# A change to a kernel

A Trainium2 kernel in raw Bass. Each change is traced through the code before it is run; then its result is given, and at the end why.

## The inputs

From the reference program:

~~~python
kernel_name = 'mk_vit_tower_d1_tok_img4096_r4_5c1ca8'
~~~

The reference program's inputs, by name, type and shape:

~~~text
x: float32 [64, 128, 64, 2]
L0_tok_log_dt: float32 [128, 2]
L0_tok_Lambda: float32 [64, 2]
L0_attn_Wq: float32 [1024, 1024]
L0_attn_Wk: float32 [1024, 256]
L0_attn_Wv: float32 [1024, 256]
L0_attn_Wo: float32 [1024, 1024]
L0_ffn_A: float32 [8, 16, 1024]
L0_ffn_B: float32 [8, 1024, 16]
L0_ffn_Wr: float32 [8, 1024]
L0_ffn_br: float32 [8]
~~~

## The kernel

This version passes the check below. Parts that the changes do not touch are left out, as marked.

~~~python
from contextlib import ExitStack
import concourse.bass as bass
import numpy as np
from concourse import mybir
f32 = mybir.dt.float32
f16 = mybir.dt.float16
ALU = mybir.AluOpType
ACT = mybir.ActivationFunctionType
AX = mybir.AxisListType
P = 128
NB = 64
T = 128
D = 1024
NS = 64
H, G, HD = 32, 8, 32
HG = H // G
# ... lines 17 to 19 left out
WS = 64.0
INV_WS = 1.0 / WS
LN_EPS = 1e-5
RECIP_EPS = 1e-7
SEG = 32
HALF = D // 2
DIG = HALF // SEG
# ... lines 27 to 32 stand in the diff
QUAD = PAIRS // 2
ZR = 4
SUMMED = (2, 3, 7)
MAGIC = 12582912.0
INV_2PI = 0.15915494309189535
TWO_PI_HI = 6.28125
TWO_PI_LO = 2.0 * float(np.pi) - 6.28125
PI_SAFE = 3.1415925
C_IDENT, C_MASK = 0, 128
# ... lines 42 to 44 left out
def constants():
# ... lines 46 to 48 left out
    inv_freq = (1.0 / np.float32(ROPE_BASE) ** (np.arange(0, HD, 2, dtype=np.float32) / HD)).astype(np.float32)
    freqs = np.arange(T, dtype=np.float32)[:, None] * inv_freq[None]
    cos, sin = np.cos(freqs).astype(np.float64), np.sin(freqs).astype(np.float64)
    for at_c, at_s, s in ((C_QC, C_QS, -INV_WS / np.sqrt(HD)), (C_KC, C_KS, INV_WS)):
        c[:, at_c:at_c + HD] = np.concatenate([cos, cos], 1) * s
        c[:, at_s:at_s + HD] = np.concatenate([-sin, sin], 1) * s
# ... lines 55 to 64 left out
def vit_layer(nc, x, log_dt, lam, wq, wk, wv, wo, fa, fb, wr, br, consts, h0, out):
    with ExitStack() as keep:
        def sbk(name, shape, dt=f32):
            return keep.enter_context(nc.sbuf_tensor(name, shape, dt))
        W = {
            "cst": sbk("cst", [P, C_N]),
            "ident16": sbk("ident16", [P, P], f16),
            "br_all": sbk("br_all", [P, NF]),
            "wq_hi": sbk("wq_hi", [P, KC, D], f16), "wq_lo": sbk("wq_lo", [P, KC, D], f16),
            "wo_hi": sbk("wo_hi", [P, KC, D], f16), "wo_lo": sbk("wo_lo", [P, KC, D], f16),
            "wkv_hi": sbk("wkv_hi", [P, KC, 512], f16), "wkv_lo": sbk("wkv_lo", [P, KC, 512], f16),
            "aw_hi": sbk("aw_hi", [P, KC, AW], f16), "aw_lo": sbk("aw_lo", [P, KC, AW], f16),
            "bm_hi": sbk("bm_hi", [P, D], f16), "bm_lo": sbk("bm_lo", [P, D], f16),
        }
        s4_stage(nc, x, log_dt, lam, wq, wk, wv, wo, fa, fb, wr, br, consts, h0, W)
        layer_stage(nc, h0, out, W)
V_Z, V_X, V_F, N_PRE = 8, 14, 19, 54
def s4_stage(nc, x, log_dt, lam, wq, wk, wv, wo, fa, fb, wr, br, consts, h0, W):
    with ExitStack() as ctx:
        def sb(name, shape, dt=f32):
            return ctx.enter_context(nc.sbuf_tensor(name, shape, dt))
        def sem(name):
            return ctx.enter_context(nc.semaphore(name))
        cst = W["cst"]
        ident = cst[:, C_IDENT:C_IDENT + P]
# ... lines 90 to 130 left out
        hps = [[ctx.enter_context(nc.psum_tensor(f"hps{i}{j}", [P, 512], f32)) for j in range(2)] for i in range(2)]
        xps = [[ctx.enter_context(nc.psum_tensor(f"xps{i}{j}", [P, 512], f32)) for j in range(2)] for i in range(2)]
# ... lines 133 to 158 left out
        h_v = h0.rearrange("c (j s) l -> s c j l", s=2)
# ... lines 160 to 170 left out
        def table(eng, k, j, s, ring):
            return eng.tensor_tensor(
# ... lines 173 to 175 left out
        with nc.Block() as block:
            @block.sync
            def _(sp):
                sp.dma_start(ldt, log_dt.rearrange("t r -> (t r)").partition_broadcast(P)).then_inc(small_in, 16)
                for r in range(2):
                    sp.dma_start(lam_p[r * NS:(r + 1) * NS, :], lam).then_inc(small_in, 16)
                sp.dma_start(cst[:, :], consts).then_inc(small_in, 16)
                sp.dma_start(W["br_all"][:, :], br.partition_broadcast(P)).then_inc(small_in, 16)
                for i in range(2):
                    sp.sem_inc(h_sent[i], 32)
                def load_x(k):
                    for s in range(2):
                        sp.dma_start(xq[64 * s:64 * s + 64, :, :],
                                     x_v[s, :, bass.ds(k * PAIRS, PAIRS), :]).then_inc(x_in, 16)
                def chunk(cc, h, last):
                    k = 2 * cc + h
                    if not last:
                        sp.wait_ge(xd_done, k + 1)
# ... lines 194 to 196 left out
                    for j in range(PAIRS):
                        if j in (0, 2, 4):
                            n = j // 2
                            sp.wait_ge(w_lo, 3 * k + n + 1)
                            ring = (3 * h + n) % 2
                            for at, src in srcs[n]:
                                sp.dma_start(wst[ring][:, at:at + src.shape[1]],
                                             src[rows_, :]).then_inc(w_in[ring], 16)
                        pair = k * PAIRS + j
                        sp.wait_ge(h_copied, 2 * pair + 6)
                        for s in range(2):
                            sp.dma_start(h_v[s, :, bass.ds(pair, 1), :].rearrange("c j l -> c (j l)"),
                                         hout[j % 2][64 * s:64 * s + 64, :]).then_inc(h_sent[j % 2], 16)
                load_x(0)
                sp.dma_start(fa_st[:, :], fa.rearrange("h r d -> (h r) d")).then_inc(ffn_in, 16)
                sp.dma_start(wr_st[:, :], wr).then_inc(ffn_in, 16)
                for h in range(NF):
                    sp.dma_start(fb_st[:, :, h * R:(h + 1) * R],
                                 fb[h].rearrange("(k p) r -> p k r", p=P)).then_inc(ffn_in, 16)
                with sp.Fori(0, CHUNKS // 2 - 1) as cc:
# ... lines 217 to 220 left out
                for i in range(2):
                    sp.wait_ge(h_sent[i], 32 * (T // 4) + 32)
            @block.gpsimd
            def _(pool):
                pool.sem_inc(z_p, 1)
# ... lines 226 to 236 left out
                def digits_i(k, ring):
# ... lines 238 to 243 left out
                    nc.gpsimd.tensor_tensor(u[ring][:, 1, :, :], m3[:, :, :], m4[:, :, :],
                                            ALU.subtract).then_inc(tab_p, 1)
# ... lines 246 to 271 left out
                for n in range(5):
                    pool.wait_ge(ffn_hi, n + 1)
                    hi, _, scaled = ffn_parts(n, "hi")
                    lo = ffn_parts(n, "lo")[0]
                    nc.gpsimd.tensor_tensor(lo, scaled, hi, ALU.subtract).then_inc(ffn_lo, 1)
                pool.wait_ge(pre_v, N_PRE)
                digits_i(0, 0)
                with pool.Fori(0, CHUNKS // 2 - 1) as cc:
# ... lines 280 to 284 left out
            def _(act):
                act.sem_inc(h_copied, 4)
# ... lines 287 to 295 left out
                def split_x(k, ring, first):
# ... lines 297 to 300 left out
                    for n in range(3):
                        last = nc.scalar.activation(xd[ring][:, :, n, :], parts[:, :, :, n % 2], ACT.Copy)
                    last.then_inc(xd_done, 1)
                def weight_hi(cc, h, n):
# ... lines 305 to 307 left out
                    nc.scalar.activation(W[name + "_hi"][:, bass.ds(k, 1), :].rearrange("p k n -> p (k n)"),
                                         wst[ring][:, 0:width], ACT.Copy, scale=WS).then_inc(w_hi, 1)
                def chunk(cc, h, last):
                    k = 2 * cc + h
                    for j in range(PAIRS):
# ... lines 313 to 322 left out
                        for n in range(2):
                            nc.scalar.activation(hout[j % 2][:, n * HALF:(n + 1) * HALF], hps[j % 2][n][:, :],
                                                 ACT.Copy).then_inc(h_copied, 1)
# ... lines 326 to 336 left out
                for n in range(5):
                    act.wait_ge(ffn_t, n + 1)
                    dst, src, scaled = ffn_parts(n, "hi")
                    nc.scalar.activation(dst, src, ACT.Copy, scale=WS)
                    nc.scalar.activation(scaled, src, ACT.Copy, scale=WS).then_inc(ffn_hi, 1)
                with act.Fori(0, CHUNKS // 2 - 1) as cc:
# ... lines 343 to 347 left out
            def _(dve):
# ... lines 349 to 355 left out
                def angles_a(k):
# ... lines 357 to 363 left out
                    V.tensor_scalar(turns[:, :, :], turns[:, :, :], MAGIC, None, ALU.subtract).then_inc(tab_v, 1)
# ... lines 365 to 406 left out
                def weight_lo(k, h, n):
# ... lines 408 to 410 left out
                    hi, lo = (W[name + s][:, bass.ds(k, 1), :].rearrange("p k n -> p (k n)") for s in ("_hi", "_lo"))
                    V.scalar_tensor_tensor(lo, wst[ring][:, 0:width], WS, hi, ALU.mult, ALU.subtract).then_inc(w_lo, 1)
# ... lines 413 to 437 left out
                dve.sem_inc(z_v, 1)
                dve.sem_inc(w_lo, 2)
                dve.sem_inc(xw_v, 4)
# ... lines 441 to 459 left out
                step(V.tensor_scalar(pk, pk, MAGIC, None, ALU.subtract))
# ... lines 461 to 484 left out
                step(V.scalar_tensor_tensor(dr, nd_r[:, 1, :], lam_p[:, 0:1], t0, ALU.mult, ALU.subtract),
# ... lines 486 to 495 left out
                step(V.tensor_tensor(gr, gr, q0, ALU.mult),
                     V.tensor_tensor(gi, t0, t1, ALU.subtract))
                step(V.tensor_tensor(gi, gi, q0, ALU.mult),
                     V.tensor_scalar(t1, gr, im_row, None, ALU.mult))
                step(V.tensor_scalar(t0, gi, im_row, None, ALU.mult),
                     V.scalar_tensor_tensor(ss[:, :], gi, neg_re_row, t1, ALU.mult, ALU.subtract))
                step(V.scalar_tensor_tensor(rr[:, :], gr, re_row, t0, ALU.mult, ALU.subtract))
# ... lines 503 to 506 left out
                V.tensor_copy(W["ident16"][:, :], ident)
                dve.wait_ge(ffn_lo, 5)
                with dve.Fori(0, CHUNKS // 2 - 1) as cc:
# ... lines 510 to 514 left out
            def _(pe):
                def transposes(k, h, q, ring):
                    pe.wait_ge(xd_done, k + 1)
                    pe.wait_ge(xw_v, 2 * q + 1)
                    for swap in range(2):
                        for j in range(QUAD):
                            parts = xd[h][:, QUAD * ring + j, swap:swap + 2, :].rearrange("p r n -> p (r n)")
                            last = pe.transpose(xps[ring][swap][:, j * P:(j + 1) * P], parts, ident)
# ... lines 523 to 546 left out
                pe.sem_inc(z_used, ZR)
                pe.wait_ge(small_in, 80)
                pe.wait_ge(ffn_in, 16 * (2 + NF))
                for n in range(5):
                    for k in range(KC if n == 2 else 4):
                        if n == 2:
                            last = pe.transpose(fps[n][:, k * NF:(k + 1) * NF], wr_st[:, k * P:(k + 1) * P],
                                                ident[0:NF, 0:NF])
                        elif n < 2:
                            at = (4 * n + k) * P
                            last = pe.transpose(fps[n][:, k * P:(k + 1) * P], fa_st[:, at:at + P], ident)
                        else:
                            last = pe.transpose(fps[n][:, k * P:(k + 1) * P], fb_st[:, 4 * (n - 3) + k, :], ident)
# ... lines 560 to 562 left out
                with pe.Fori(0, CHUNKS // 2 - 1) as cc:
# ... lines 564 to 567 left out
def layer_stage(nc, h0, out, W):
    with ExitStack() as ctx:
        def sb(name, shape, dt=f32):
            return ctx.enter_context(nc.sbuf_tensor(name, shape, dt))
        def sem(name):
            return ctx.enter_context(nc.semaphore(name))
        cst, ident16 = W["cst"], W["ident16"]
        ident = cst[:, C_IDENT:C_IDENT + P]
        mask = cst[:, C_MASK:C_MASK + P]
        h_ln = sb("h_ln", [P, D])
        h_res = sb("h_res", [P, D])
        xn = [sb(f"xn{i}", [P, D]) for i in range(2)]
        xt_hi = [sb(f"xt_hi{i}", [P, KC, P], f16) for i in range(2)]
        xt_lo = [sb(f"xt_lo{i}", [P, KC, P], f16) for i in range(2)]
        bn = [sb(f"bn{i}", [P, 12]) for i in range(2)]
        mv = [sb(f"mv{i}", [P, 2]) for i in range(2)]
        nrm = [sb(f"nrm{i}", [P, 8]) for i in range(2)]
        rt_c = sb("rt_c", [P, 512])
        rt_s = sb("rt_s", [P, 512])
        qr = sb("qr", [P, 512])
        qs = sb("qs", [P, H, 2, 2, HD], f16)
        kt_c = sb("kt_c", [P, G * HD])
        kt_s = sb("kt_s", [P, G * HD])
        kr = sb("kr", [P, G * HD])
        ks = sb("ks", [P, G, 2, 2, HD], f16)
        vf = sb("vf", [P, G * HD])
        v_hi = sb("v_hi", [P, G * HD], f16)
        v_lo = sb("v_lo", [P, G * HD], f16)
        qt = [sb(f"qt{i}", [P, HG * P], f16) for i in range(2)]
        kt = sb("kt", [P, G, P], f16)
        sm = [sb(f"sm{i}", [P, HG * P]) for i in range(2)]
        smin = [sb(f"smin{i}", [P, HG]) for i in range(2)]
# ... lines 600 to 607 stand in the diff
        z8 = sb("z8", [P, NF])
        e8 = sb("e8", [P, NF])
        w8 = sb("w8", [P, NF])
        s8 = sb("s8", [P, 4])
        ls = sb("ls", [P, P])
        ls_hi = sb("ls_hi", [P, P], f16)
# ... lines 614 to 620 stand in the diff
        pc = ctx.enter_context(nc.psum_tensor("pc", [P, 512], f32))
        tq = ctx.enter_context(nc.psum_tensor("tq", [P, 1024], f16))
        tx = ctx.enter_context(nc.psum_tensor("tx", [P, 512], f32))
        tx16 = tx[:, :].bitcast(f16)
        ln_in = sem("ln_in")
        res_in = sem("res_in")
# ... lines 627 to 633 stand in the diff
        wo_done = sem("wo_done")
        ctx_used = sem("ctx_used")
        low_done = sem("low_done")
        out_done = sem("out_done")
        xt_done = [sem(f"xt_done{i}") for i in range(2)]
        kt_done = sem("kt_done")
        lst_done = sem("lst_done")
# ... lines 641 to 647 stand in the diff
        xth_done = [sem(f"xth_done{i}") for i in range(2)]
        low_e = sem("low_e")
        lsh_done = sem("lsh_done")
        qh_done = sem("qh_done")
        kh_done = sem("kh_done")
        vh_done = sem("vh_done")
# ... lines 654 to 660 stand in the diff
        kv_used = sem("kv_used")
        q_used = sem("q_used")
        h1_done = sem("h1_done")
        h2_done = sem("h2_done")
        low_v = sem("low_v")
        lsl_done = sem("lsl_done")
        qd_done = sem("qd_done")
# ... lines 668 to 672 left out
        vl_done = sem("vl_done")
        p_norm = sem("p_norm")
        FIRST, LAST = 3, NB - 3
        def has(b):
            return not isinstance(b, int) or 0 <= b < NB
        def reached(eng, s, per, b, k=0):
            if isinstance(b, int):
                if b < 0 or per * b + k == 0:
                    return
                if b >= NB:
                    b, k = NB, 0
# ... lines 684 to 689 stand in the diff
            for m, (s, per, ahead, k) in enumerate(tiles):
                if isinstance(i, int) or m == (n - 1) % len(tiles):
                    reached(pe, s, per, i + ahead - (m >= n), k)
        def wo_free(eng, b, g):
            if g < KC - 1:
                reached(eng, ctx_used, KC - 1, b - 1, g + 1)
            else:
                reached(eng, wo_done, 2, b)
        PA = ((kv_used, 1, 1, 1), (h1_done, 2, -1, 1), (q_used, 2, 1, 2))
        PB = ((h2_done, 2, -2, 1), (h1_done, 2, -1, 2), (low_v, 5, -1, 5))
        PC = ((h2_done, 2, -2, 2), (q_used, 2, 1, 1))
        TX = ((xtl_done[0], 2, 1, 2), (lsl_done, 1, -2, 1), (kt_copied, 2, 1, 1), (xtl_done[1], 2, -1, 1),
              (xtl_done[1], 2, -1, 2), (kt_copied, 2, 1, 2), (xtl_done[0], 2, 2, 1))
        def bodies(eng, body):
            for i in range(-2, FIRST):
                body(i)
            with eng.Fori(FIRST, LAST) as i:
                body(i)
            for i in range(LAST, NB + 2):
                body(i)
        with nc.Block() as block:
            @block.sync
# ... lines 712 to 727 stand in the diff
            @block.tensor
            def _(pe):
                def products(ps, x_hi, x_lo, name, cols, k0, k1):
                    w_hi, w_lo = W[name + "_hi"], W[name + "_lo"]
                    for k in range(k0, k1):
                        pe.matmul(ps, x_hi[:, k, :], w_hi[:, k, cols], start=(k == 0), stop=False)
# ... lines 734 to 736 left out
                def scores(i, s):
# ... lines 738 to 743 left out
                    for j in range(HG):
# ... lines 745 to 747 left out
                def q_transpose(b, g):
                    if not has(b):
                        return
                    reached(pe, qd_done, 2, b, 1 + g // (G // 2))
                    reached(pe, qt_copied, G, b, g)
                    for j in range(HG):
                        last = pe.transpose(tq[:, j * P:(j + 1) * P],
# ... lines 755 to 778 stand in the diff
                        return
                    reached(pe, ln_x[w], 1, b, 1)
                    bank_free(pe, i, TX, n)
                    for j in range(4):
                        at = (4 * tile + j) * P
                        last = pe.transpose(tx[:, j * P:(j + 1) * P], xn[w][:, at:at + P], ident)
# ... lines 785 to 842 left out
                    last = products(pb[:, 0:AW], xt_hi[1], xt_lo[1], "aw", slice(0, AW), k0, k1)
                    if k1 == KC:
                        last.then_inc(low_done, 1)
                def ls_transpose(i):
                    if not has(i - 2):
                        return
                    reached(pe, low_v, 5, i - 2, 5)
                    bank_free(pe, i, TX, 1)
                    pe.transpose(tx[:, 0:P], ls[:, :], ident).then_inc(lst_done, 1)
                def body(i):
                    for s in range(G):
                        scores(i, s)
                        if s == 2:
                            wo_half(i, 0, 0, 2)
                        if s == 3:
                            wo_half(i, 1, 2, 3)
                        if s == 6:
                            q_half(i, 0, 6, 8)
                        if s == 7:
                            x_transpose(1, i - 1, 1, i, 4)
                        q_transpose(*group(i, s + 1))
                        if s == 2:
                            wo_half(i, 0, 2, 3)
                        if s == 4:
                            wo_half(i, 1, 4, 6)
                        if s == 5:
# ... lines 869 to 875 stand in the diff
                        if s == 1:
                            kv(i, 5, 6)
                            ls_transpose(i)
                            kv(i, 6, 8)
                        if s == 2:
                            wo_half(i, 0, 3, 4)
# ... lines 882 to 885 left out
                            q_half(i, 0, 0, 1)
                            wo_half(i, 0, 7, 8)
                        if s == 5:
                            q_half(i, 0, 3, 4)
                        if s == 6:
                            q_half(i, 1, 2, 3)
# ... lines 892 to 898 stand in the diff
                            out_half(i, 0)
                            out_half(i, 1)
                        if s == 2:
                            wo_half(i, 1, 1, 2)
                        if s == 3:
                            wo_half(i, 1, 3, 4)
# ... lines 905 to 916 left out
                bodies(pe, body)
            @block.scalar
            def _(act):
                A = nc.scalar
                def copy_qt(b, g):
                    if not has(b):
                        return
                    reached(act, qt_done, G, b, g + 1)
                    pb_, pg = group(b, g - 2)
                    reached(act, s_done, G, pb_, pg + 1)
                    A.activation(qt[g % 2][:, :], tq[:, 0:HG * P], ACT.Copy).then_inc(qt_copied, 1)
                def exps(b, g):
# ... lines 929 to 946 stand in the diff
                    reached(act, pv_done, G, b, g + 1)
                    wo_free(act, b, g)
                    A.activation(ctx_hi[:, g, :], pv_ps[:, 0:P], ACT.Copy).then_inc(ctxh_done, 1)
                def norm_root(w, b):
                    if not has(b):
                        return
                    reached(act, ln_v[w], 8, b, 4)
                    A.activation(nrm[w][:, 1:2], nrm[w][:, 0:1], ACT.Ln).then_inc(ln_y[w], 1)
                    reached(act, ln_y[w], 2, b, 1)
                    A.activation(nrm[w][:, 2:3], nrm[w][:, 1:2], ACT.Exp, scale=-0.5).then_inc(ln_y[w], 1)
                def norm_apply(w, b):
# ... lines 958 to 961 left out
                    A.activation(xn[w][:, :], (h_ln, h1)[w][:, :], ACT.Identity, bias=nrm[w][:, 6:7],
                                 scale=nrm[w][:, 5:6]).then_inc(ln_x[w], 1)
                def xt_high(w, b, tile):
# ... lines 965 to 967 left out
                    A.activation(xt_hi[w][:, 4 * tile:4 * tile + 4, :],
                                 tx[:, :].rearrange("p (k t) -> p k t", k=4), ACT.Copy).then_inc(xth_done[w], 1)
                def copy_kt_a(b):
# ... lines 971 to 973 left out
                    A.activation(kt[:, 0:4, :], tx16[:, 0:4 * P].rearrange("p (k t) -> p k t", k=4),
                                 ACT.Copy).then_inc(kt_copied, 1)
                def q_high_b(b):
# ... lines 977 to 980 left out
                    A.activation(qs[:, 16:32, 0, 0, :], qr[:, :].rearrange("p (h d) -> p h d", d=HD),
                                 ACT.Copy).then_inc(qh_done, 1)
                def k_high(b):
                    if not has(b):
                        return
                    reached(act, k_sum, 1, b, 1)
                    reached(act, kt_done, 2, b)
                    A.activation(ks[:, :, 0, 0, :], kr[:, :].rearrange("p (h d) -> p h d", d=HD),
                                 ACT.Copy).then_inc(kh_done, 1)
                def v_high(b):
                    if not has(b):
                        return
                    reached(act, kv_used, 1, b, 1)
                    reached(act, pv_done, G, b)
                    A.activation(v_hi[:, :], vf[:, :], ACT.Copy).then_inc(vh_done, 1)
                def router_exp(b):
                    if not has(b):
                        return
                    reached(act, low_v, 5, b, 2)
                    A.activation(e8[:, :], z8[:, :], ACT.Exp, bias=s8[:, 0:1],
                                 accum_out=s8[:, 1:2]).then_inc(low_e, 1)
                def ls_high(b):
                    if not has(b):
                        return
                    reached(act, lst_done, 1, b, 1)
                    reached(act, out_done, 2, b)
                    A.activation(ls_hi[:, :], tx[:, 0:P], ACT.Copy).then_inc(lsh_done, 1)
                def body(i):
                    for s in range(G):
                        copy_qt(*group(i, s + 1))
                        if s == 0:
                            xt_high(0, i + 1, 1)
                        if s == 1:
                            ls_high(i - 2)
                            v_high(i)
                        if s == 4:
# ... lines 1017 to 1026 stand in the diff
                        if s == 5:
                            norm_root(1, i - 1)
                            norm_apply(0, i + 2)
                            norm_apply(1, i - 1)
                            copy_kt_a(i + 1)
                        if s == 6:
                            xt_high(1, i - 1, 1)
                        if s == 7:
                            xt_high(0, i + 2, 0)
                A.preload_act_table_set("natural_log_exp_and_others")
                bodies(act, body)
            @block.vector
            def _(dve):
                V = nc.vector
                def mask_min(b, g):
# ... lines 1042 to 1044 left out
                    pb_, pg = group(b, g - 2)
                    reached(dve, exp_done, G, pb_, pg + 1)
                    hold_waits(dve)
                    for j in range(HG):
                        V.tensor_tensor_reduce(sm[g % 2][:, j * P:(j + 1) * P], s_ps[:, j * P:(j + 1) * P],
                                               mask, 1.0, 3e38, ALU.add, ALU.min,
                                               smin[g % 2][:, j:j + 1]).then_inc(masked, 1)
                def reciprocals(b, g):
                    if not has(b):
# ... lines 1054 to 1064 stand in the diff
                    reached(dve, ctxh_done, G, b, g + 1)
                    V.tensor_tensor(ctx_lo[:, g, :], pv_ps[:, 0:P], ctx_hi[:, g, :], ALU.subtract).then_inc(ctxl_done, 1)
                def norm_half(w, src, b, half):
                    V.bn_stats(bn[w][:, 6 * half:6 * half + 6], src[:, 512 * half:512 * half + 512]).then_inc(ln_v[w], 1)
                def norm_stats(w, b):
                    reached(dve, ln_v[w], 8, b, 2)
                    hold_waits(dve)
# ... lines 1072 to 1086 left out
                def norm1_stats(b):
                    if not has(b):
                        return
                    dve.wait_ge(ln_in, 16 * b + 16)
                    norm_half(0, h_ln, b, 0)
                    norm_half(0, h_ln, b, 1)
                    norm_stats(0, b)
                def xt_low(w, b, tile):
# ... lines 1095 to 1097 left out
                    V.tensor_tensor(xt_lo[w][:, 4 * tile:4 * tile + 4, :], tx[:, :].rearrange("p (k t) -> p k t", k=4),
                                    xt_hi[w][:, 4 * tile:4 * tile + 4, :], ALU.subtract).then_inc(xtl_done[w], 1)
                def rotate(cos_part, sin_part, src, n, at_c, at_s):
                    x4 = src.rearrange("p (h a d) -> p h a d", h=n, a=2)
                    c = cst[:, at_c:at_c + HD].unsqueeze(1).broadcast_to([P, n, HD])
                    V.tensor_tensor(cos_part.rearrange("p (h d) -> p h d", d=HD),
                                    src.rearrange("p (h d) -> p h d", d=HD), c, ALU.mult)
                    y4 = sin_part.rearrange("p (h a d) -> p h a d", h=n, a=2)
                    for a in range(2):
                        sn = cst[:, at_s + a * HD // 2:at_s + (a + 1) * HD // 2]
                        last = V.tensor_tensor(y4[:, :, a, :], x4[:, :, 1 - a, :],
                                               sn.unsqueeze(1).broadcast_to([P, n, HD // 2]), ALU.mult)
                    return last
                def kv_rotate(b):
# ... lines 1112 to 1114 left out
                    reached(dve, vl_done, 1, b)
                    reached(dve, k_sum, 1, b)
                    V.tensor_scalar(vf[:, :], pa[:, G * HD:], INV_WS, None, ALU.mult)
                    rotate(kt_c[:, :], kt_s[:, :], pa[:, 0:G * HD], G, C_KC, C_KS).then_inc(kv_used, 1)
# ... lines 1119 to 1124 left out
                def q_high_a(b):
# ... lines 1126 to 1129 left out
                    V.tensor_copy(qs[:, 0:16, 0, 0, :], qr[:, :].rearrange("p (h d) -> p h d", d=HD)).then_inc(qh_done, 1)
# ... lines 1131 to 1150 left out
                def residual1(b, half):
# ... lines 1152 to 1154 left out
                    dve.wait_ge(res_in, 16 * b + 16)
                    cols = slice(512 * half, 512 * half + 512)
                    V.scalar_tensor_tensor(h1[:, cols], (pa, pb)[half][:, :], INV_WS, h_res[:, cols],
                                           ALU.mult, ALU.add).then_inc(h1_done, 1)
                    reached(dve, h1_done, 2, b, half + 1)
# ... lines 1160 to 1162 left out
                def residual2(b, half):
# ... lines 1164 to 1166 left out
                    if half == 0:
                        reached(dve, out_sent, 16, b)
                    cols = slice(512 * half, 512 * half + 512)
                    V.scalar_tensor_tensor(h2[:, cols], (pb, pc)[half][:, :], INV_WS, h1[:, cols],
                                           ALU.mult, ALU.add).then_inc(h2_done, 1)
# ... lines 1172 to 1185 left out
                    V.tensor_scalar(w8[:, :], e8[:, :], s8[:, 2:3], FFN_SCALE * INV_WS, ALU.mult, ALU.mult).then_inc(low_v, 1)
                    reached(dve, low_v, 5, b, 4)
                    V.tensor_tensor(ls[:, :].rearrange("p (h r) -> p h r", r=R),
                                    pb[:, 0:P].rearrange("p (h r) -> p h r", r=R),
                                    w8[:, :].unsqueeze(2).broadcast_to([P, NF, R]), ALU.mult).then_inc(low_v, 1)
                def ls_low(b):
                    if not has(b):
                        return
                    reached(dve, lsh_done, 1, b, 1)
                    V.tensor_tensor(ls_lo[:, :], tx[:, 0:P], ls_hi[:, :], ALU.subtract).then_inc(lsl_done, 1)
                def body(i):
                    for s in range(G):
                        if s == 0:
                            router_max(i - 2)
                        mask_min(i, s)
                        if s == 0:
                            xt_low(0, i + 1, 1)
                        if s == 1:
                            ls_low(i - 2)
                            kv_rotate(i + 1)
                            residual2(i - 2, 0)
                            q_double(i, 1)
                        if s == 2:
                            norm1_stats(i + 2)
                        if s == 4:
                            norm_refine(0, i + 2)
                            k_double(i + 1)
                        if s == 5:
                            residual1(i - 1, 1)
                        if s == 6:
                            q_rotate(i + 1, 0)
                            q_high_a(i + 1)
                        if s == 7:
                            xt_low(1, i - 1, 1)
                            copy_kt_b(i + 1)
                            q_rotate(i + 1, 1)
                        reciprocals(i, s)
                        if s == 1:
# ... lines 1224 to 1233 stand in the diff
                            residual1(i - 1, 0)
                        if s == 6:
                            q_double(i + 1, 0)
                        if s == 7:
                            xt_low(0, i + 2, 0)
                bodies(dve, body)
            @block.gpsimd
            def _(pool):
                def normalise(b, g):
# ... lines 1243 to 1245 left out
                    p3 = pr[g % 2][:, :].rearrange("p (j k) -> p j k", j=HG)
                    nc.gpsimd.tensor_tensor(p3, p3, rinv[g % 2][:, :].unsqueeze(2).broadcast_to([P, HG, P]),
                                            ALU.mult).then_inc(p_norm, 1)
                def sum_q(b, half):
# ... lines 1250 to 1252 left out
                    pb_, ph = (b, 0) if half else (b - 1, 1)
                    reached(pool, qh_done, 2, pb_, ph + 1)
                    reached(pool, ql_done, 2, pb_, ph + 1)
                    nc.gpsimd.tensor_tensor(qr[:, :], rt_c[:, :], rt_s[:, :], ALU.add).then_inc(q_sum, 1)
                def q_low(b, half):
# ... lines 1258 to 1261 left out
                    nc.gpsimd.tensor_tensor(part[:, :, 1, :], qr[:, :].rearrange("p (h d) -> p h d", d=HD),
                                            part[:, :, 0, :], ALU.subtract).then_inc(ql_done, 1)
# ... lines 1264 to 1267 left out
                    reached(pool, kh_done, 1, b)
                    reached(pool, kl_done, 1, b)
                    nc.gpsimd.tensor_tensor(kr[:, :], kt_c[:, :], kt_s[:, :], ALU.add).then_inc(k_sum, 1)
                def k_low(b):
                    if not has(b):
                        return
                    reached(pool, kh_done, 1, b, 1)
                    nc.gpsimd.tensor_tensor(ks[:, :, 1, 0, :], kr[:, :].rearrange("p (h d) -> p h d", d=HD),
                                            ks[:, :, 0, 0, :], ALU.subtract).then_inc(kl_done, 1)
                def v_low(b):
                    if not has(b):
                        return
                    reached(pool, vh_done, 1, b, 1)
                    nc.gpsimd.tensor_tensor(v_lo[:, :], vf[:, :], v_hi[:, :], ALU.subtract).then_inc(vl_done, 1)
                def body(i):
                    for s in range(G):
                        if s == 0:
                            sum_q(i, 1)
                        normalise(i, s)
                        if s == 0:
                            v_low(i)
                            q_low(i, 1)
                        if s == 2:
                            sum_k(i + 1)
                        if s == 3:
                            k_low(i + 1)
                        if s == 5:
                            sum_q(i + 1, 0)
                            q_low(i + 1, 0)
                bodies(pool, body)
_INS = ['x', 'L0_tok_log_dt', 'L0_tok_Lambda', 'L0_attn_Wq', 'L0_attn_Wk', 'L0_attn_Wv', 'L0_attn_Wo',
        'L0_ffn_A', 'L0_ffn_B', 'L0_ffn_Wr', 'L0_ffn_br']
def kernel(**inputs):
# ... lines 1301 to 1309 left out
    h0 = nc.dram_tensor("h0", (NB, T, D), f32).ap()
    out = nc.dram_tensor("out", (NB, T, D), f32, kind="ExternalOutput").ap()
    x, log_dt, lam, wq, wk, wv, wo, fa, fb, wr, br, consts = args
    vit_layer(nc, x, log_dt, lam, wq, wk, wv, wo, fa, fb, wr, br, consts, h0, out)
    r = run_bass_kernel_spmd(nc, [arrays], core_ids=[0])
    return r.results[0]["out"]
~~~

## The check

Each version is built for the chip and then run in the instruction-level simulator with its race detector on. The run must end, and the outputs must be finite and agree with the reference within bounds. A version can fail by a data race, a semaphore race, a deadlock, NaN or inf, wrong values, a read of memory that it has not written, or a refusal by the build. The simulator fills memory that was never written with NaN and refuses most reads of bytes that still belong to an earlier tile.

## Change 1, to the kernel above

~~~diff
--- before.py
+++ after.py
@@ -27,6 +27,7 @@
 NPOS = DIG + SEG
 FFN_SCALE = 2.0 * NF
 ROPE_BASE = 500000.0
+RP = 4
 TC = 16
 CHUNKS = T // TC
 PAIRS = TC // 2
@@ -600,8 +601,8 @@
         pr = [sb(f"pr{i}", [P, HG * P]) for i in range(2)]
         rsum = [sb(f"rsum{i}", [P, HG]) for i in range(2)]
         rinv = [sb(f"rinv{i}", [P, HG]) for i in range(2)]
-        pt_hi = sb("pt_hi", [P, HG * P], f16)
-        pt_lo = sb("pt_lo", [P, HG * P], f16)
+        p16 = [sb(f"p16{i}", [P, 2 * HG * P], f16) for i in range(2)]
+        pt = [sb(f"pt{i}", [P, 2 * HG, P], f16) for i in range(RP)]
         ctx_hi = sb("ctx_hi", [P, G, P], f16)
         ctx_lo = sb("ctx_lo", [P, G, P], f16)
         h1 = sb("h1", [P, D])
@@ -614,7 +615,6 @@
         ls_lo = sb("ls_lo", [P, P], f16)
         h2 = sb("h2", [P, D])
         s_ps = ctx.enter_context(nc.psum_tensor("s_ps", [P, 512], f32))
-        pt_ps = ctx.enter_context(nc.psum_tensor("pt_ps", [P, 512], f32))
         pv_ps = ctx.enter_context(nc.psum_tensor("pv_ps", [P, 512], f32))
         pa = ctx.enter_context(nc.psum_tensor("pa", [P, 512], f32))
         pb = ctx.enter_context(nc.psum_tensor("pb", [P, 512], f32))
@@ -627,7 +627,8 @@
         out_sent = sem("out_sent")
         s_done = sem("s_done")
         qt_done = sem("qt_done")
-        pt_done = sem("pt_done")
+        pt_in = [sem(f"pt_in{i}") for i in range(RP)]
+        sp_held = sem("sp_held")
         pv_done = sem("pv_done")
         kv_done = sem("kv_done")
         q_done = sem("q_done")
@@ -641,7 +642,7 @@
         qt_copied = sem("qt_copied")
         kt_copied = sem("kt_copied")
         exp_done = sem("exp_done")
-        pth_done = sem("pth_done")
+        ph_done = sem("ph_done")
         ctxh_done = sem("ctxh_done")
         ln_y = [sem(f"ln_y{i}") for i in range(2)]
         ln_x = [sem(f"ln_x{i}") for i in range(2)]
@@ -654,7 +655,7 @@
         waits_held = sem("waits_held")
         masked = sem("masked")
         rinv_done = sem("rinv_done")
-        ptl_done = sem("ptl_done")
+        pl_done = sem("pl_done")
         ctxl_done = sem("ctxl_done")
         ln_v = [sem(f"ln_v{i}") for i in range(2)]
         xtl_done = [sem(f"xtl_done{i}") for i in range(2)]
@@ -684,6 +685,8 @@
             eng.wait_ge(s, per * b + k)
         def hold_waits(dve):
             dve.sem_inc(waits_held, 1)
+        def landed(eng, b, g):
+            reached(eng, pt_in[g % RP], 16 * (G // RP), b, 16 * (g // RP + 1))
         def group(i, s):
             return (i - 1, s + G) if s < 0 else (i + 1, s - G) if s >= G else (i, s)
         def bank_free(pe, i, tiles, n):
@@ -712,16 +715,26 @@
             def _(sp):
                 def row(ap, b):
                     return ap[bass.ds(b, 1), :, :].rearrange("b t d -> (b t) d")
+                def p_transpose(b, g):
+                    if not has(b):
+                        return
+                    reached(sp, pl_done, G, b, g + 1)
+                    pb_, pg = group(b, g - RP)
+                    reached(sp, pv_done, G, pb_, pg + 1)
+                    sp.sem_inc(sp_held, 1)
+                    sp.dma_start_transpose(pt[g % RP][:, :, :], p16[g % 2][:, :]).then_inc(pt_in[g % RP], 16)
                 def body(i):
-                    if has(i - 1):
-                        reached(sp, h1_done, 2, i - 1)
-                        sp.dma_start(h_res[:, :], row(h0, i - 1)).then_inc(res_in, 16)
-                    if has(i - 2):
-                        reached(sp, h2_done, 2, i - 2, 2)
-                        sp.dma_start(row(out, i - 2), h2[:, :]).then_inc(out_sent, 16)
-                    if has(i + 3):
-                        reached(sp, ln_x[0], 1, i + 2, 1)
-                        sp.dma_start(h_ln[:, :], row(h0, i + 3)).then_inc(ln_in, 16)
+                    for s in range(G):
+                        if s == 0 and has(i - 1):
+                            reached(sp, h1_done, 2, i - 1)
+                            sp.dma_start(h_res[:, :], row(h0, i - 1)).then_inc(res_in, 16)
+                        if s == 2 and has(i - 2):
+                            reached(sp, h2_done, 2, i - 2, 2)
+                            sp.dma_start(row(out, i - 2), h2[:, :]).then_inc(out_sent, 16)
+                        if s == 6 and has(i + 3):
+                            reached(sp, ln_x[0], 1, i + 2, 1)
+                            sp.dma_start(h_ln[:, :], row(h0, i + 3)).then_inc(ln_in, 16)
+                        p_transpose(*group(i, s - 1))
                 sp.dma_start(h_ln[:, :], row(h0, 0)).then_inc(ln_in, 16)
                 bodies(sp, body)
                 sp.wait_ge(out_sent, 16 * NB)
@@ -755,24 +768,16 @@
                                             qs[:, HG * g + j, :, :, :].rearrange("p a b d -> p (a b d)"),
                                             ident16[:, :])
                     last.then_inc(qt_done, 1)
-                def p_transpose(b, g):
-                    if not has(b):
-                        return
-                    reached(pe, p_norm, G, b, g + 1)
-                    reached(pe, ptl_done, G, b, g)
-                    for j in range(HG):
-                        last = pe.transpose(pt_ps[:, j * P:(j + 1) * P], pr[g % 2][:, j * P:(j + 1) * P], ident)
-                    last.then_inc(pt_done, 1)
                 def values(b, g):
                     if not has(b):
                         return
-                    reached(pe, ptl_done, G, b, g + 1)
+                    landed(pe, b, g)
                     reached(pe, vl_done, 1, b, 1)
                     reached(pe, ctxl_done, G, b, g)
-                    for n, (v, pt) in enumerate(((v_hi, pt_hi), (v_lo, pt_hi), (v_hi, pt_lo))):
+                    for n, (v, lo) in enumerate(((v_hi, 0), (v_lo, 0), (v_hi, HG))):
                         for j in range(HG):
                             last = pe.matmul(pv_ps[j * HD:(j + 1) * HD, 0:P], v[:, g * HD:(g + 1) * HD],
-                                             pt[:, j * P:(j + 1) * P], start=(n == 0), stop=(n == 2))
+                                             pt[g % RP][:, lo + j, :], start=(n == 0), stop=(n == 2))
                     last.then_inc(pv_done, 1)
                 def x_transpose(w, b, tile, i, n):
                     if not has(b):
@@ -869,7 +874,7 @@
                             q_half(i, 0, 1, 3)
                         if s == 6:
                             q_half(i, 1, 0, 2)
-                        values(*group(i, s - 2))
+                        values(*group(i, s - 3))
                         if s == 0:
                             x_transpose(0, i + 1, 1, i, 0)
                             kv(i, 0, 2)
@@ -892,7 +897,6 @@
                         if s == 7:
                             q_half(i, 1, 6, 8)
                             k_transpose(i + 1, 1, i, 5)
-                        p_transpose(*group(i, s - 1))
                         if s == 0:
                             kv(i, 2, 5)
                         if s == 1:
@@ -929,18 +933,20 @@
                     if not has(b):
                         return
                     pb_, pg = group(b, g - 2)
-                    reached(act, pt_done, G, pb_, pg + 1)
+                    reached(act, pl_done, G, pb_, pg + 1)
                     for j in range(HG):
                         reached(act, masked, 4 * G, b, 4 * g + j + 1)
                         last = A.activation(pr[g % 2][:, j * P:(j + 1) * P], sm[g % 2][:, j * P:(j + 1) * P], ACT.Exp,
                                             bias=smin[g % 2][:, j:j + 1], scale=-1.0,
                                             accum_out=rsum[g % 2][:, j:j + 1])
                     last.then_inc(exp_done, 1)
-                def pt_high(b, g):
-                    if not has(b):
-                        return
-                    reached(act, pt_done, G, b, g + 1)
-                    A.activation(pt_hi[:, :], pt_ps[:, :], ACT.Copy).then_inc(pth_done, 1)
+                def p_high(b, g):
+                    if not has(b):
+                        return
+                    reached(act, p_norm, G, b, g + 1)
+                    pb_, pg = group(b, g - 2)
+                    landed(act, pb_, pg)
+                    A.activation(p16[g % 2][:, 0:HG * P], pr[g % 2][:, :], ACT.Copy).then_inc(ph_done, 1)
                 def ctx_high(b, g):
                     if not has(b):
                         return
@@ -1017,10 +1023,10 @@
                             k_high(i + 1)
                             norm_root(0, i + 2)
                         exps(i, s)
-                        ctx_high(*group(i, s - 2))
+                        ctx_high(*group(i, s - 3))
                         if s == 6:
                             xt_high(1, i - 1, 0)
-                        pt_high(*group(i, s - 1))
+                        p_high(*group(i, s - 1))
                         if s == 0:
                             q_high_b(i)
                             router_exp(i - 2)
@@ -1054,11 +1060,12 @@
                         return
                     reached(dve, exp_done, G, b, g + 1)
                     V.reciprocal(rinv[g % 2][:, :], rsum[g % 2][:, :]).then_inc(rinv_done, 1)
-                def pt_low(b, g):
-                    if not has(b):
-                        return
-                    reached(dve, pth_done, G, b, g + 1)
-                    V.tensor_tensor(pt_lo[:, :], pt_ps[:, :], pt_hi[:, :], ALU.subtract).then_inc(ptl_done, 1)
+                def p_low(b, g):
+                    if not has(b):
+                        return
+                    reached(dve, ph_done, G, b, g + 1)
+                    V.tensor_tensor(p16[g % 2][:, HG * P:], pr[g % 2][:, :], p16[g % 2][:, 0:HG * P],
+                                    ALU.subtract).then_inc(pl_done, 1)
                 def ctx_low(b, g):
                     if not has(b):
                         return
@@ -1224,10 +1231,10 @@
                             residual2(i - 2, 1)
                         if s == 5:
                             norm_refine(1, i - 1)
-                        ctx_low(*group(i, s - 2))
+                        ctx_low(*group(i, s - 3))
                         if s == 6:
                             xt_low(1, i - 1, 0)
-                        pt_low(*group(i, s - 1))
+                        p_low(*group(i, s - 1))
                         if s == 0:
                             router_weights(i - 2)
                         if s == 4:
~~~

### Trace

1. Hunks, in order.
 - `RP = 4` is new.
 - SBUF: `pt_hi` and `pt_lo` go. `p16` (2 x [128, 1024] f16) and `pt` (4 x [128, 8, 128] f16) come in.
 - PSUM: `pt_ps` goes.
 - Semaphores: `pt_done`, `pth_done` and `ptl_done` go. `pt_in[0..3]`, `sp_held`, `ph_done` and `pl_done` come in.
 - Helper `landed` is added.
 - Sync: the body is split into 8 slots, and `p_transpose` becomes a DMA transpose issued at slot s for group s-1.
 - PE: `p_transpose` is removed; `values` reads `pt[g % RP]` and moves from s-2 to s-3.
 - ScalarE: `exps` waits on `pl_done`; `pt_high` becomes `p_high`; `ctx_high` moves from s-2 to s-3.
 - VectorE: `pt_low` becomes `p_low`; `ctx_low` moves from s-2 to s-3.

2. Space. SBUF grows by 4096 + 8192 - 2048 = 10240 bytes per partition. The printed tiles come to about 84 KB for the layer stage and about 92 KB for `W` (taking AW near 136 and a few hundred constant columns), against roughly 208 KiB usable. The margin is wide. PSUM drops from eight banks to seven: `s_ps`, `pv_ps`, `pa`, `pb`, `pc`, `tq`, `tx`.

3. Is the transpose legal? It is issued from `sp`, its dtype is f16, its source has 128 partitions and its destination is SBUF. The Trainium skill's DMA page asks for HWDGE, a 2-byte dtype, partitions in multiples of 16, and an SBUF destination with 32-byte alignment. The 2048-byte tiles fit those terms. All transposes come from the one SP stream in the printed code, so the two-stream corruption does not arise. The page does not say how a [128, 1024] source maps onto a [128, 8, 128] destination; the natural reading is `pt[k, j, q] = p16[q, 128*j + k]`. Under it `lo = 0` selects the four high blocks and `lo = HG` the four low blocks, which matches `values`.

4. Counts of `pt_in`. Groups g and g+4 share a ring, so each block adds 32 to each semaphore. `landed` for (0,0) waits 16, (0,4) waits 32 and (1,0) waits 32 + 16 = 48. Can two DMAs be in flight on one semaphore? The transpose of g waits `pv_done` for g-4, and `values(g-4)` waited for `landed(g-4)`, so no. `sp_held` has no waiter in the printed lines.

5. Buffer reuse.
 - `p16[g % 2]`: `p_high(g)` waits `landed(g-2)`, so the DMA read is over. `p_low(g)` follows by `ph_done`, and the DMA by `pl_done`.
 - `pr[g % 2]`: `exps(g)` waits `pl_done` of g-2. Since `p_low` waits `ph_done`, and `p_high` waits `p_norm`, all earlier users are finished.
 - `pt[g % 4]`: closed by the `pv_done` wait in the sync `p_transpose`.
 No race appears here.

6. Sync slots. At s=0 the `h1_done` wait is for block i-2, produced by VectorE in body i-1. At s=2 the `h2_done` wait is met by `residual2(i-2, 0)` and `residual2(i-2, 1)`, both under s == 1 on VectorE. At s=6 the `ln_x[0]` wait is met by `norm_apply(0, i + 2)` in ScalarE slot 5. `p_transpose` for s-1 needs `p_low` of s-1 in VectorE slot s. None of these waits points ahead of its slot in a closing way.

7. The delay of `values` by one slot needs a check of every wait on `pv_done`. Under s-2, group (i-1, 7) was computed in PE slot 1 of body i. Under s-3 it is computed in slot 2: `group(i, 2 - 3) = (i-1, 7)`. Waits that require it are `ctx_high`, the sync transpose (four groups behind) and `v_high`. The last reads `reached(act, pv_done, G, b)`, so `v_high(b)` needs all eight groups of block b-1.

8. Where is `v_high` issued? ScalarE's body has, unchanged,
 `if s == 1:` / `ls_high(i - 2)` / `v_high(i)`,
 and later in the same slot `exps(i, s)`, then `ctx_high(*group(i, s - 3))`. Does `values(i-1, 7)` need anything that ScalarE issues after `v_high(i)`? `values` has `reached(pe, ctxl_done, G, b, g)`. For (i-1, 7) that means `ctx_low(i-1, 6)` is done. `ctx_low` has `reached(dve, ctxh_done, G, b, g + 1)`, so `ctx_high(i-1, 6)` must be done. At s-3, `ctx_high(i-1, 6)` is issued where s - 3 = -2, that is s = 1, after `v_high(i)` in the same slot.

9. With numbers, body i=1 (unrolled, because `FIRST` is 3):
 - ScalarE slot 0 issues `ctx_high(group(1, -3)) = (0, 5)`, so `ctxh_done` reaches 6.
 - ScalarE slot 1 reaches `v_high(1)`. Its `kv_used` wait aside, it waits `pv_done >= 8`.
 - PE slot 0 runs `values(0, 5)` (`pv_done` 6) and slot 1 runs `values(0, 6)`, waiting `ctxl_done >= 6`, which VectorE can supply. `pv_done` becomes 7.
 - PE slot 2 holds `values(0, 7)`, which waits `ctxl_done >= 7`.
 - The seventh `ctxl_done` is `ctx_low(0, 6)`, waiting `ctxh_done >= 7`.
 - The seventh `ctxh_done` is `ctx_high(0, 6)`, in ScalarE slot 1 behind `v_high(1)`.
 So `pv_done` stays at 7 and ScalarE waits for 8. The Trainium skill describes the ScalarE queue as strict FIFO, so nothing behind `v_high` can pass it.

10. Could an earlier return skip the wait? `has(1)` is true, `per * b + k` is 8, and `b` is neither negative nor at `NB`, so the wait is emitted. Could block 0 do without it? `v_high(0)` has product 0 and returns at once, so the first closing is in body 1. In the earlier version `ctx_high(0, 6)` was issued in slot 0 of body 1, ahead of `v_high(1)`, and `values(0, 7)` in PE slot 1, so the loop was open there. The diff has no hunk that touches `v_high` or its slot.

11. Other consumers of the delay. `wo_half(i, 0, 0, 2)` starts at s == 2, and the printed piece for group 7 follows it, so it does not ask for context before its slot. `wo_free` only gets more slack. No second cycle is found.

12. Weighing. The space, the operands under the natural mapping, the counts and the ring reuse all close. The cycle `v_high(1)` -> `values(0, 7)` -> `ctx_low(0, 6)` -> `ctx_high(0, 6)` -> (queue order) `v_high(1)` holds on every schedule, and is met in body 1 before any output is sent. The forecast is a deadlock. A refusal of the transpose operands by the builder is the lesser possibility.

Verdict before the run: it deadlocks (chance of passing: 3 in 100).

### Result

The version deadlocked.

~~~text
DeadlockException: Deadlock detected!
simulate(): machine quiescent with 10 timeline(s) still parked — deadlock:
  Core 0: PL waits for ACT, ACT waits for PE, PE waits for DVE, DVE waits for PL.
  The program has branches, so an instruction said to be still to come may never run.
  Core 0: PL is stuck at I-9101 (TensorTensor, kernel.py:1288): vh_done (Sem161) is 1 and must be >= 2. ACT I-6328 (Activation, kernel.py:1001) would add 1, but ACT is stuck at it; 5 more instructions would add to it.
  Core 0: ACT is stuck at I-6328 (Activation, kernel.py:1001): pv_done (Sem135) is 7 and must be >= 8. PE I-3294 (Matmult, kernel.py:779) would add 1, but comes 27 instructions after I-3262, where PE is stuck; 48 more instructions would add to it.
  Core 0: PE is stuck at I-3262 (EventSemaphore, just before kernel.py:746): kv_used (Sem171) is 2 and must be >= 3. DVE I-7792 (TensorTensor, kernel.py:1115) would add 1, but comes 4 instructions after I-7788, where DVE is stuck; 4 more instructions would add to it.
  Core 0: DVE is stuck at I-7788 (EventSemaphore, just before kernel.py:1124): vl_done (Sem183) is 1 and must be >= 2. PL I-9101 (TensorTensor, kernel.py:1288) would add 1, but PL is stuck at
~~~

## Trying a fix

Step 9 holds, but the message, cut at its end, closes a wider ring. In body 1 `v_high(1)` needs `pv_done` 8, so `values(0, 7)`. PE stands before it, likely in `wo_half(1, 0, 0, 2)`, wanting `kv_used` 3. VectorE's `kv_rotate(2)` wants `vl_done` 2, Pool's `v_low(1)` wants `vh_done` 2, and that is `v_high(1)`. Moving `values` to `s - 3` put group 7 behind that projection; the moved `ctx_high` and `ctx_low` put group 6 behind `v_high` and `kv_rotate`. A repair must order all three: `values` right after `scores`, `ctx_low` ahead of `kv_rotate`, `v_high` behind `ctx_high`. `v_high` must stay in slot 1, since slot 2 opens with `copy_qt`, whose `q_transpose` follows the projection. Ring buffers chosen by block parity would not suit the runtime loop.

~~~diff
--- before.py
+++ after.py
@@ -858,4 +858,5 @@
                     for s in range(G):
                         scores(i, s)
+                        values(*group(i, s - 3))
                         if s == 2:
                             wo_half(i, 0, 0, 2)
@@ -875,5 +876,4 @@
                         if s == 6:
                             q_half(i, 1, 0, 2)
-                        values(*group(i, s - 3))
                         if s == 0:
                             x_transpose(0, i + 1, 1, i, 0)
@@ -1019,5 +1019,4 @@
                         if s == 1:
                             ls_high(i - 2)
-                            v_high(i)
                         if s == 4:
                             k_high(i + 1)
@@ -1031,4 +1030,6 @@
                             q_high_b(i)
                             router_exp(i - 2)
+                        if s == 1:
+                            v_high(i)
                         if s == 5:
                             norm_root(1, i - 1)
@@ -1206,4 +1207,5 @@
                             router_max(i - 2)
                         mask_min(i, s)
+                        ctx_low(*group(i, s - 3))
                         if s == 0:
                             xt_low(0, i + 1, 1)
@@ -1232,5 +1234,4 @@
                         if s == 5:
                             norm_refine(1, i - 1)
-                        ctx_low(*group(i, s - 3))
                         if s == 6:
                             xt_low(1, i - 1, 0)
~~~

`ctx_high(0, 6)` and `ctx_low(0, 6)` now precede both blocked calls, so `values(0, 7)` runs after `scores(1, 2)`; `v_high(1)`, `v_low(1)` and `kv_rotate(2)` then follow. Waits, counts and space are unchanged. The three-slot delay stays. The new risk is a ring through a left-out PE line in slot 1 that needs `residual2`, or the operand mapping of the DMA transpose, which the deadlock may have hidden. Neither shows in the printed lines, so a pass is more likely. Chance of passing: 73 in 100.

The patched version passed the check.

The run confirms that the three moves together clear the deadlock; no run tested one alone, and no chip ran the patched version. It cures the fault and keeps the three-slot delay, but reorders `values` and `ctx_low` in all eight slots. "A repair must order all three" is too strong, and the sentence against ring buffers by block parity is false: two bodies per `Fori` turn fix the parity, and `LAST - FIRST` is 58, an even count. With `v_hi` doubled in that way, `v_high(1)` need not wait for `values(0, 7)`. That PE stood in `wo_half` is inferred from the `PA` table and the order of the calls, since the body of `wo_half` is left out.

## Why change 1 failed

The rule comes from code and message: a wait must not need an instruction that is queued behind another one which waits, directly or through other engines, for the first waiter to finish. Before the change, `values(0, 7)` ran in PE slot 1, ahead of the slot 2 projection, and `ctx_high(0, 6)` ran in slot 0, ahead of `v_high(1)`.

A chip would hang too: the Trainium skill gives strict FIFO queues for ScalarE and VectorE and in-order matmuls, and the waits are in the program.

The trace in hindsight. Steps 8 to 10 decided it: `v_high(1)` needs the eighth `pv_done`, which never comes. Their return path, through `ctx_low(0, 6)` and `ctx_high(0, 6)`, is real in the code but is not the ring reported.

Step 11 is false: "No second cycle is found". The ring reported runs through Pool and VectorE, and PE meets it before `values(0, 7)`. Step 11 also rested on the left-out body of `wo_half`. Moving `v_high` behind `ctx_high` alone would have left that ring closed.

The patched version opens both. Its edits do not touch the transpose, so the pass, with its comparison of outputs, bears out the mapping that step 3 took as natural.

To carry over. When an instruction is moved to another slot in a software pipeline, list every wait on its semaphore. Check that no waiter, directly or through further waits and queue order on any engine, now holds back the moved instruction or work that it needs. Follow data, bank and buffer waits alike.
